# Hand-written drain of the last group in the pipelined GAT kernel: second-layer work on a spare PSUM pair, buffers reused from the x tiles, final layernorms shared between engines

A Trainium2 kernel in raw Bass, reviewed for correctness before it was run.

## The reference

~~~python
import numpy as np
import jax
import jax.numpy as jnp
def _softmax(x, axis=-1):
    return jax.nn.softmax(x, axis=axis)
def _gelu(x):
    return jax.nn.gelu(x, approximate=True)
def _silu(x):
    return jax.nn.silu(x)
def _sigmoid(x):
    return jax.nn.sigmoid(x)
def _layernorm(x, axis=-1, eps=1e-05):
    m = jnp.mean(x, axis=axis, keepdims=True)
    v = jnp.var(x, axis=axis, keepdims=True)
    return (x - m) / jnp.sqrt(v + eps)
def _scatter_add(tgt, idx, src, axis=0):
    return tgt.at[idx].add(src)
def _segment_sum(src, seg, n):
    return jax.ops.segment_sum(src, seg, n)
kernel_name = 'mk_adj_resnorm_d1_adj_r2_98479e'
def setup_inputs(seed: int=0):
    np.random.seed(seed)
    _w = jnp.asarray
    def _rec_inputs():
        import jax
        import jax.numpy as jnp
        _gk = jax.random.key(seed)
        x = 7.22e-05 + 1 * jax.random.normal(jax.random.fold_in(_gk, 1), (128, 64, 256), jnp.float32)
        _a = jax.random.bernoulli(jax.random.fold_in(_gk, 2), 0.125, (64, 64))
        adj = _a.astype(jnp.int32)
        return (x, adj)
    x, adj = _rec_inputs()
    def _L0_gnn_setup():
        import jax, jax.numpy as jnp
        import numpy as np
        LEAKY_ALPHA = 0.01
        NEG_INF = -1000000000.0
        LN_EPS = 1e-05
        def _gat_heads(x, adj, W, a):
            O = W.shape[-1]
            Wh = jnp.einsum('bnf,hfo->bhno', x, W)
            f1 = jnp.einsum('bhno,ho->bhn', Wh, a[:, :O])
            f2 = jnp.einsum('bhno,ho->bhn', Wh, a[:, O:])
            e = f1[:, :, :, None] + f2[:, :, None, :]
            e = jnp.where(e > 0, e, LEAKY_ALPHA * e)
            e = jnp.where(adj[None, None] > 0, e, NEG_INF)
            attn = jax.nn.softmax(e, axis=-1)
            return jnp.einsum('bhnm,bhmo->bhno', attn, Wh)
        key = jax.random.key(seed)
        ks = jax.random.split(key, 10)
        B, N, F_in, F_hid, H, F_out, D_ff = (8, 1024, 256, 256, 4, 256, 256)
        s = 0.05
        return {'enc_inputs': jax.random.normal(ks[0], (B, N, F_in), jnp.float32), 'adj': jax.random.randint(ks[1], (N, N), 0, 2, jnp.int32), 'W_heads': jax.random.normal(ks[2], (H, F_in, F_hid), jnp.float32) * s, 'a_heads': jax.random.normal(ks[3], (H, 2 * F_hid), jnp.float32) * s, 'W_out': jax.random.normal(ks[4], (H * F_hid, F_out), jnp.float32) * s, 'a_out': jax.random.normal(ks[5], (2 * F_out,), jnp.float32) * s, 'w1': jax.random.normal(ks[6], (F_out, D_ff), jnp.float32) * s, 'b1': jnp.zeros((D_ff,), jnp.float32), 'w2': jax.random.normal(ks[7], (D_ff, F_out), jnp.float32) * s, 'b2': jnp.zeros((F_out,), jnp.float32), 'ln_gamma': jnp.ones((F_out,), jnp.float32), 'ln_beta': jnp.zeros((F_out,), jnp.float32)}
    _L0_gnn_all = _L0_gnn_setup()
    _L0_gnn_in = {k: v for k, v in _L0_gnn_all.items() if k in ('W_heads', 'a_heads', 'W_out', 'a_out', 'w1', 'b1', 'w2', 'b2', 'ln_gamma', 'ln_beta')}
    del _L0_gnn_all
    return {'x': x, 'adj': adj, 'L0_gnn_W_heads': _L0_gnn_in['W_heads'], 'L0_gnn_a_heads': _L0_gnn_in['a_heads'], 'L0_gnn_W_out': _L0_gnn_in['W_out'], 'L0_gnn_a_out': _L0_gnn_in['a_out'], 'L0_gnn_w1': _L0_gnn_in['w1'], 'L0_gnn_b1': _L0_gnn_in['b1'], 'L0_gnn_w2': _L0_gnn_in['w2'], 'L0_gnn_b2': _L0_gnn_in['b2'], 'L0_gnn_ln_gamma': _L0_gnn_in['ln_gamma'], 'L0_gnn_ln_beta': _L0_gnn_in['ln_beta']}
def reference(x, adj, L0_gnn_W_heads, L0_gnn_a_heads, L0_gnn_W_out, L0_gnn_a_out, L0_gnn_w1, L0_gnn_b1, L0_gnn_w2, L0_gnn_b2, L0_gnn_ln_gamma, L0_gnn_ln_beta):
    import jax
    import jax.numpy as jnp
    def _L0_gnn_ref(enc_inputs, adj, W_heads, a_heads, W_out, a_out, w1, b1, w2, b2, ln_gamma, ln_beta):
        import jax, jax.numpy as jnp
        import numpy as np
        LEAKY_ALPHA = 0.01
        NEG_INF = -1000000000.0
        LN_EPS = 1e-05
        def _gat_heads(x, adj, W, a):
            O = W.shape[-1]
            Wh = jnp.einsum('bnf,hfo->bhno', x, W)
            f1 = jnp.einsum('bhno,ho->bhn', Wh, a[:, :O])
            f2 = jnp.einsum('bhno,ho->bhn', Wh, a[:, O:])
            e = f1[:, :, :, None] + f2[:, :, None, :]
            e = jnp.where(e > 0, e, LEAKY_ALPHA * e)
            e = jnp.where(adj[None, None] > 0, e, NEG_INF)
            attn = jax.nn.softmax(e, axis=-1)
            return jnp.einsum('bhnm,bhmo->bhno', attn, Wh)
        B, N, _ = enc_inputs.shape
        h = jax.nn.elu(_gat_heads(enc_inputs, adj, W_heads, a_heads))
        h = jnp.transpose(h, (0, 2, 1, 3)).reshape(B, N, -1)
        out = _gat_heads(h, adj, W_out[None], a_out[None])[:, 0]
        out = jax.nn.elu(out)
        ffn = jnp.maximum(out @ w1 + b1, 0.0) @ w2 + b2
        y = ffn + out
        mu = jnp.mean(y, axis=-1, keepdims=True)
        var = jnp.var(y, axis=-1, keepdims=True)
        return (y - mu) / jnp.sqrt(var + LN_EPS) * ln_gamma + ln_beta
    x = _layernorm(x + _L0_gnn_ref(x, adj, L0_gnn_W_heads, L0_gnn_a_heads, L0_gnn_W_out, L0_gnn_a_out, L0_gnn_w1, L0_gnn_b1, L0_gnn_w2, L0_gnn_b2, L0_gnn_ln_gamma, L0_gnn_ln_beta), axis=-1)
    return x
_drawn_inputs = setup_inputs
def setup_inputs(seed=0):
    import zlib
    import numpy as np
    out = dict(_drawn_inputs(seed))
    spreads = {'L0_gnn_b1': (0.0, 0.1),
     'L0_gnn_b2': (0.0, 0.1),
     'L0_gnn_ln_gamma': (1.0, 0.2),
     'L0_gnn_ln_beta': (0.0, 0.1)}
    factors = {}
    for name, (base, spread) in spreads.items():
        noise = np.random.default_rng([zlib.crc32(name.encode()), seed]).standard_normal(out[name].shape)
        drawn = base * np.exp(spread * noise) if base else spread * noise
        out[name] = jnp.asarray(drawn.astype(out[name].dtype))
    for name, factor in factors.items():
        out[name] = (out[name] * factor).astype(out[name].dtype)
    return out
~~~

## The kernel before

This version passed the check below.

Parts that the change does not touch are left out, as marked.

~~~python
from contextlib import ExitStack
import numpy as np
import concourse.bass as bass
from concourse import mybir
F32 = mybir.dt.float32
F32R = mybir.dt.float32r
BF16 = mybir.dt.bfloat16
I32 = mybir.dt.int32
ALU = mybir.AluOpType
ACT = mybir.ActivationFunctionType
X = mybir.AxisListType.X
P = 128
T = 4
BIG = float(2.0 ** 100)
ALPHA = 0.01
EPS = 1e-5
def build(nc, x, adj, W_heads, a_heads, W_out, a_out, w1, b1, w2, b2, ln_gamma, ln_beta, out):
    B, N, F = x.shape
    HD, _, O = W_heads.shape
    FT, OT = F // P, O // P
    KT = HD * OT
    GROUPS = B * N // (P * T)
    ROWS = P * T
    WC = O + 2
# ... lines 25 to 27 left out
    def graphs(g):
        return x[bass.ds(g * 2 * T, 2 * T)].rearrange("b m f -> m b f")
    def rows(ap, g):
        return ap[bass.ds(g * ROWS, ROWS), :].rearrange("(t p) f -> p t f", p=P)
    with ExitStack() as ctx:
        def sb(name, shape, dt=F32):
            return ctx.enter_context(nc.sbuf_tensor(name, [P] + shape, dt))[:]
        def sem(name):
            return ctx.enter_context(nc.semaphore(name))
# ... lines 37 to 81 left out
                        .rearrange("p (o n) -> p o n", o=OT) for i in range(2))
        spare = sb("spare", [1])
        st1, mv1 = sb("st1", [T, 6]), sb("mv1", [T, 2])
        rs1, nm1, ve1 = sb("rs1", [T]), sb("nm1", [T]), sb("ve1", [T])
        st2, mv2 = sb("st2", [T, 6]), sb("mv2", [T, 2])
        rs2, nm2, ve2 = sb("rs2", [T]), sb("nm2", [T]), sb("ve2", [T])
        yn = sb("yn", [T, O])
        xr = sb("xr", [T, F])
        xT_1 = o_full
        a_sb = score_work[:, 1:3].rearrange("p i (h w o) -> p (i h) w o", w=2, o=O)
        Wh_raw = [yn, o_full.rearrange("p o n -> p (o n)").rearrange("p (h o) -> p h o", h=HD)]
        Wo_raw = h_work[:, 0:KT * WC].rearrange("p (k c) -> p k c", c=WC)
        w12_raw = yn.rearrange("p (i k) o -> p i k o", i=2)
        ao_sb, b2_sb, b2_r = xr[:, 0:2], xr[:, 2], xr[:, 3]
        b2_p = sb("b2_p", [O], BF16)
        heavy = [ctx.enter_context(nc.psum_tensor(f"heavy{i}", [P, 2, 512], F32))[:] for i in range(2)]
        light = [ctx.enter_context(nc.psum_tensor(f"light{i}", [P, 2, 512], F32))[:] for i in range(2)]
        product = [heavy[i // 4].rearrange("p b (c o) -> p (b c) o", o=O)[:, i % 4] for i in range(8)]
        def tiles(ap, c):
            return ap.rearrange("p b (u c) -> p (b u) c", c=c)
        s_load_a, s_load = sem("s_load_a"), sem("s_load")
# ... lines 103 to 129 left out
        oh_done, ol_done = sem("oh_done"), sem("ol_done")
        h1_done, h1_relu = sem("h1_done"), sem("h1_relu")
        h1h_done, h1l_done = sem("h1h_done"), sem("h1l_done")
        ff_done = sem("ff_done")
        ln1, ln1_pow, ln1_norm = sem("ln1"), sem("ln1_pow"), sem("ln1_norm")
        xr_loaded, resid = sem("xr_loaded"), sem("resid")
        xr_beta, scaled = sem("xr_beta"), sem("scaled")
        ln2, ln2_pow, ln2_norm = sem("ln2"), sem("ln2_pow"), sem("ln2_norm")
        stored = sem("stored")
        block = ctx.enter_context(nc.Block())
        LAST = GROUPS - 1
        def has(g):
            return not isinstance(g, int) or 0 <= g <= LAST
        def later(g):
            return not isinstance(g, int) or g > 0
        def pt_place(g, u):
            return heavy[1] if isinstance(g, int) and g == 0 and u == 0 else light[u]
        def pt_half(copy, g, u):
            return copy(att1T[:, 2 * u:2 * u + 2].rearrange("p t h n -> p t (h n)"), pt_place(g, u))
        def spread(eng, i, f2):
            return eng.tensor_mul(diag[:, i].rearrange("p t h m -> p (t h) m"), ident64.unsqueeze(1).broadcast_to([P, T * HD, N]),
                                  f2.rearrange("p t h -> p (t h)").unsqueeze(2).broadcast_to([P, T * HD, N]))
        def att_low_part(eng):
            a = att1.rearrange("p t h d m -> p (t h) d m")
            return eng.tensor_sub(a[:, :, 1].bitcast(F32R), e1.rearrange("p t h m -> p (t h) m"), a[:, :, 0])
        def periods(eng, period):
            for p in range(3):
                period(p)
            with eng.Fori(3, GROUPS - 2) as p:
                period(p)
            for p in range(GROUPS - 2, GROUPS + 2):
                period(p)
        @block.sync
        def _(sp):
            sp.dma_start(a_sb, a_heads.rearrange("h (w o) -> h w o", w=2).partition_broadcast(P)).then_inc(s_load_a, 16)
            for ft in range(FT):
                sp.dma_start(Wh_raw[ft], W_heads[:, ft * P:(ft + 1) * P, :].rearrange("h p o -> p h o")).then_inc(s_load_w[ft], 16)
                sp.dma_start(x_sb[ft * N:(ft + 1) * N], graphs(0)).then_inc(x_loaded[ft], 16)
            for b in range(2):
                sp.dma_start(adj_sb[b * N:(b + 1) * N], adj).then_inc(s_adj, 16)
            sp.dma_start(ao_sb, a_out.rearrange("(w o) -> w o", w=2).partition_broadcast(P)).then_inc(s_load, 16)
            sp.dma_start(Wo_raw[:, :, 0:O], W_out.rearrange("(k p) o -> p k o", p=P)).then_inc(s_load, 16)
            sp.dma_start(b1_sb, b1.rearrange("(t p) -> p t", p=P), allow_slow_non_contiguous=True).then_inc(s_load, 16)
            for dst, src in ((b2_sb, b2), (gamma_sb, ln_gamma), (beta_sb, ln_beta)):
                sp.dma_start(dst, src.partition_broadcast(P)).then_inc(s_load, 16)
            sp.wait_ge(s_weights, 2)
            sp.wait_ge(s_front, 2)
            for i, w in enumerate((w1, w2)):
                sp.dma_start(w12_raw[:, i], w.rearrange("(k p) o -> p k o", p=P)).then_inc(s_load_w12, 16)
            def load_x(g):
                if not has(g):
                    return
                sp.wait_ge(xs_done, g)
                sp.wait_ge(xt_done, g)
                for d in range(2):
                    sp.dma_start(x_sb[d * N:(d + 1) * N], graphs(g)).then_inc(x_loaded[d], 16)
            def load_xr(g):
                if not has(g):
                    return
                if later(g):
                    sp.wait_ge(stored, 16 * g)
                else:
                    sp.wait_ge(s_b2, 1)
                sp.dma_start(xr, rows(x_rows, g)).then_inc(xr_loaded, 16)
            def store(g):
                if not has(g):
                    return
                sp.wait_ge(ln2_norm, g + 1)
                sp.dma_start(rows(out_rows, g), xr).then_inc(stored, 16)
            def period(p):
                load_x(p + 2)
                store(p - 2)
                load_xr(p - 1)
            load_x(1)
            periods(sp, period)
            sp.wait_ge(stored, 16 * GROUPS)
        @block.gpsimd
        def _(pool):
            g_ = nc.gpsimd
            g_.memset(ident, 0.0).then_inc(s_const, 1)
            pool.wait_ge(s_const, 1)
            g_.affine_select(out=ident, in_=ident, compare_op=ALU.not_equal, fill=1.0, base=0,
                             pattern=[[-1, P]], channel_multiplier=1).then_inc(s_const, 1)
            pool.wait_ge(s_front, 1)
            def low_part(lo, raw, hi, n):
                pool.wait_ge(s_wcopy, n)
                g_.tensor_sub(lo, raw, hi.bitcast(F32)).then_inc(s_weights, 1)
            def split_x(g):
                if not has(g):
                    return
                pool.wait_ge(xh_done, g + 1)
                g_.tensor_sub(x_lo, x_sb, x_hi.bitcast(F32)).then_inc(xs_done, 1)
            def att_low(g):
                if not has(g):
# ... lines 224 to 226 left out
            def spread_f2_high(g):
# ... lines 228 to 232 left out
                spread(g_, 0, f2_hi.bitcast(F32)).then_inc(diag_ready, 1)
            def spread_g2(g):
                if not has(g):
                    return
                if later(g):
                    pool.wait_ge(s2_done, g)
                for i, g2 in enumerate((g2_hi.bitcast(F32), g2_lo)):
                    pool.wait_ge(g12_out, 4 * g + 3 + i)
                    g_.tensor_mul(diag2[:, i], ident64.unsqueeze(1).broadcast_to([P, T, N]),
                                  g2.unsqueeze(2).broadcast_to([P, T, N])).then_inc(diag2_ready, 1)
            def h_low(g, h):
                if not has(g):
                    return
# ... lines 246 to 249 left out
                g_.tensor_sub(h_lo[:, h], h_full[h % 2], h_hi[:, h].bitcast(F32)).then_inc(hl_done, 1)
            def o_low(g):
                if not has(g):
                    return
                if later(g):
                    pool.wait_ge(ff_done, g)
                pool.wait_ge(o_elu, g + 1)
                pool.wait_ge(oh_done, g + 1)
                g_.tensor_sub(o_lo, o_full, o_hi.bitcast(F32)).then_inc(ol_done, 1)
            def inverse_root(g, ln, mv_eps, rs, done):
                if not has(g):
                    return
                pool.wait_ge(ln, 4 * g + 3)
                g_.tensor_tensor(rs, mv_eps, half, ALU.pow).then_inc(done, 1)
            def scale(g):
                if has(g):
                    pool.wait_ge(ln1_norm, g + 1)
                    g_.tensor_mul(yn, yn, gamma_sb.unsqueeze(1).broadcast_to([P, T, O])).then_inc(scaled, 1)
            def add_residual(g):
                if has(g):
                    pool.wait_ge(xr_beta, g + 1)
                    pool.wait_ge(scaled, g + 1)
                    g_.tensor_add(xr, yn, xr).then_inc(resid, 1)
            def period(p):
                scale(p - 2)
                h_low(p, 0)
# ... lines 276 to 289 left out
                low_part(W_lo[:, ft], Wh_raw[ft], W_hi[:, ft], ft + 1)
            spread_f2_high(0)
            split_x(0)
            low_part(w1_lo, w12_raw[:, 0], w1_hi, 3)
            low_part(w2_lo, w12_raw[:, 1], w2_hi, 4)
            spread_f2_high(1)
            low_part(Wo_lo, Wo_raw, Wo_hi, 5)
            split_x(1)
            periods(pool, period)
        @block.scalar
        def _(act):
            s_ = nc.scalar
            def copy(dst, src):
                return s_.activation(dst, src, ACT.Copy)
            for ft in range(FT):
                act.wait_ge(s_load_w[ft], 16)
                copy(W_hi[:, ft], Wh_raw[ft]).then_inc(s_wcopy, 1)
            def x_high(g):
                if not has(g):
# ... lines 309 to 311 left out
                for d in range(2):
                    act.wait_ge(x_loaded[d], 16 * (g + 1))
                copy(x_hi, x_sb).then_inc(xh_done, 1)
            def xt_copy(g):
                if not has(g):
                    return
                act.wait_ge(xt_done, g + 1)
                if isinstance(g, int) and g == 1:
                    act.wait_ge(s_weights, 2)
                    act.wait_ge(s_front, 2)
                    copy(xT_1, light[0]).then_inc(xt_out, 1)
                    return
                if later(g):
                    act.wait_ge(al_done, g)
                if has(g - 3):
                    act.wait_ge(sm2, 9 * (g - 3) + 9)
                copy(xT, light[0]).then_inc(xt_out, 1)
            def exp_1(g):
                if not has(g):
                    return
                act.wait_ge(sm1, 9 * g + 6)
                s_.activation(e1, e1, ACT.Exp).then_inc(exp1, 1)
            def att_high(g):
                if not has(g):
                    return
                act.wait_ge(sm1, 9 * g + 9)
                copy(att1.rearrange("p t h d m -> p (t h) d m")[:, :, 0].bitcast(F32R), e1.rearrange("p t h m -> p (t h) m")
                     ).then_inc(ah_done, 1)
            def exp_2(g):
                if not has(g):
                    return
                act.wait_ge(sm2, 9 * g + 6)
                s_.activation(e2, e2, ACT.Exp).then_inc(exp2, 1)
            def pt_copy(g, u):
                if not has(g):
                    return
                act.wait_ge(pt_done, 2 * g + 2 - u)
                if later(g):
                    act.wait_ge(y_done, 4 * g)
                pt_half(copy, g, u).then_inc(pt_out, 1)
            def y_high(g, t):
                if not has(g):
# ... lines 354 to 357 left out
                copy(Y_hi[:, :, :, t].rearrange("p f h n -> p (f h) n"),
                     heavy[t % 2].rearrange("p f (h n) -> p (f h) n", n=P)).then_inc(y_hi, 1)
            def h_exps(g, h):
                if not has(g):
                    return
                act.wait_ge(h_done, 4 * g + h + 1)
                if h > 1 or later(g):
                    act.wait_ge(hl_done, 4 * g + h - 1)
                s_.activation(h_full[h % 2], heavy[h % 2], ACT.Exp).then_inc(h_expd, 1)
            def h_high(g, h):
                if not has(g):
                    return
                act.wait_ge(h_elu, 4 * g + h + 1)
                if h == 0 and later(g):
                    act.wait_ge(w_done, 2 * g)
                copy(h_hi[:, h], h_full[h % 2]).then_inc(hh_done, 1)
            def w_high(g, u):
                if not has(g):
                    return
                act.wait_ge(w_done, 2 * g + u + 1)
                if u == 0 and later(g):
                    act.wait_ge(o_done, g)
                copy(wh_hi[:, 2 * u:2 * u + 2], heavy[u][:, :, 0:O]).then_inc(w_hi_s, 1)
            def pt2_high(g):
                if not has(g):
                    return
                act.wait_ge(pt2_done, g + 1)
                if later(g):
                    act.wait_ge(o_done, g)
                copy(att2T_hi.rearrange("p t n -> p (t n)"), light[1][:, 0]).then_inc(pt2_hi, 1)
            def o_exps(g):
                if not has(g):
                    return
                act.wait_ge(o_done, g + 1)
                if later(g):
                    act.wait_ge(ol_done, g)
                s_.activation(o_full, light[1], ACT.Exp).then_inc(o_expd, 1)
            def o_high(g):
                if not has(g):
                    return
                act.wait_ge(o_elu, g + 1)
                if later(g):
                    act.wait_ge(ff_done, g)
                copy(o_hi, o_full).then_inc(oh_done, 1)
            def h1_act(g):
                if not has(g):
                    return
                act.wait_ge(h1_done, g + 1)
                if later(g):
                    act.wait_ge(h1l_done, g)
                s_.activation(h1_full[:, 0], light[1][:, 0], ACT.Relu, bias=b1_sb[:, 0:1])
                s_.activation(h1_full[:, 1], light[1][:, 1], ACT.Relu, bias=b1_sb[:, 1:2]).then_inc(h1_relu, 1)
                act.wait_ge(h1_relu, g + 1)
                if later(g):
                    act.wait_ge(ff_done, g)
                copy(h1_hi, h1_full).then_inc(h1h_done, 1)
            def norm(dst, src, rs, nm, done):
                for t in range(T):
                    last = s_.activation(dst[:, t], src[:, t], ACT.Identity, bias=nm[:, t:t + 1], scale=rs[:, t:t + 1])
                last.then_inc(done, 1)
            def norm_1(g):
                if not has(g):
                    return
                act.wait_ge(ln1, 4 * g + 4)
                if later(g):
                    act.wait_ge(resid, g)
                norm(yn, tiles(light[1], O), rs1, nm1, ln1_norm)
            def norm_2(g):
                if not has(g):
                    return
                act.wait_ge(ln2, 4 * g + 4)
                norm(xr, xr, rs2, nm2, ln2_norm)
            def period(p):
                h_exps(p, 0)
                norm_1(p - 2)
# ... lines 433 to 463 left out
            act.wait_ge(s_load_w12, 16 * 2)
            copy(w1_hi, w12_raw[:, 0]).then_inc(s_wcopy, 1)
            copy(w2_hi, w12_raw[:, 1]).then_inc(s_wcopy, 1)
            exp_1(0)
            xt_copy(1)
            att_high(0)
            pt_copy(0, 1)
            act.wait_ge(s_wo, 2)
            copy(Wo_hi, Wo_raw).then_inc(s_wcopy, 1)
            for t in range(T):
                y_high(0, t)
            x_high(1)
            periods(act, period)
        @block.vector
        def _(dve):
            v_ = nc.vector
            setup = [0]
            def link(ins):
                setup[0] += 1
                ins.then_inc(s_setup, 1)
                dve.wait_ge(s_setup, setup[0])
            v_.memset(half, -0.5)
            v_.memset(ones_b, 1.0)
# ... lines 487 to 494 left out
            v_.tensor_copy(ident_b, ident)
            v_.tensor_add(ident64, ident[:, 0:N], ident[:, N:P]).then_inc(s_front, 1)
            dve.wait_ge(s_load_a, 16)
            for ft in range(FT):
                dve.wait_ge(s_load_w[ft], 16)
                for h in range(HD):
                    for w in range(2):
# ... lines 502 to 504 left out
                if ft == 0:
                    link(last)
            last.then_inc(s_front, 1)
            def mask():
                dve.wait_ge(s_adj, 16 * 2)
                link(v_.tensor_scalar(mask64, adj_sb, 0.0, BIG, ALU.is_gt, ALU.mult))
                v_.tensor_scalar(mask_b.rearrange("p u h m -> p (u h) m"), mask64.unsqueeze(1).broadcast_to([P, 2 * HD, N]),
                                 -BIG, None, ALU.add).then_inc(s_front, 1)
            def score_column(w):
                dve.wait_ge(s_load, 16 * 6)
                for k in range(KT):
# ... lines 516 to 518 left out
                    if k % 4 == 3 and k < KT - 1:
                        link(last)
                last.then_inc(s_wo, 1)
                if w == 0:
                    dve.wait_ge(s_wo, 1)
            def b2_parts():
                for i in range(3):
                    link(v_.tensor_copy(b2_p, b2_r if i else b2_sb))
                    last = v_.tensor_copy(b2_rows[32 * i:32 * i + 1], b2_p[32 * i:32 * i + 1])
                    if i < 2:
                        link(v_.tensor_sub(b2_r, b2_r if i else b2_sb, b2_p))
                last.then_inc(s_b2, 1)
            def f_copy(g):
                if not has(g):
# ... lines 533 to 549 left out
            def scores(g, done, sm, psum, own, e, mx, ml, read):
# ... lines 551 to 553 left out
                J = e.shape[1]
# ... lines 555 to 561 left out
                dve.wait_ge(sm, 9 * g + 3)
                v_.scalar_tensor_tensor(ml, mx, ALPHA, mx, ALU.mult, ALU.max).then_inc(sm, 1)
                dve.wait_ge(sm, 9 * g + 5)
                v_.tensor_sub(e, e, ml.unsqueeze(2).broadcast_to([P, J, N])).then_inc(sm, 1)
            def softmax(g, exp, sm, e, z, att, transposed, n):
                dve.wait_ge(exp, g + 1)
                J = e.shape[1]
# ... lines 569 to 576 left out
                for s, c in halves:
                    last = v_.tensor_mul(att[s, :, c], e[s], z[s].unsqueeze(2).broadcast_to([s.stop - s.start, J, N]))
                last.then_inc(sm, 1)
            def flat(ap):
                return ap.rearrange("p t h m -> p (t h) m")
# ... lines 582 to 587 left out
            def softmax_1(g):
                if has(g):
                    softmax(g, exp1, sm1, flat(e1), row(z1), flat(e1), pt_done, 2)
            def scores_2(g):
                if has(g):
                    scores(g, s2_done, sm2, light[0][:, 0, 0:T * N].rearrange("p (t m) -> p t m", m=N),
                           g12[:, :, 0:1].rearrange("p t c -> p (t c)"), e2, mx2, ml2, exp2)
            def softmax_2(g):
                if has(g):
                    softmax(g, exp2, sm2, e2, z2, att2, pt2_done, 1)
            def y_low(g, t):
# ... lines 599 to 604 left out
                v_.tensor_sub(lo, heavy[t % 2].rearrange("p f (h n) -> p (f h) n", n=P), hi.bitcast(F32)
                              ).then_inc(y_lo, 1)
            def h_finish(g, h):
                if not has(g):
                    return
                dve.wait_ge(h_expd, 4 * g + h + 1)
                full = h_full[h % 2]
                v_.tensor_scalar(full, full, 1.0, -1.0, ALU.min, ALU.add).then_inc(h_min, 1)
                dve.wait_ge(h_min, 4 * g + h + 1)
                v_.tensor_max(full, heavy[h % 2], full).then_inc(h_elu, 1)
            def w_low(g, u):
                if not has(g):
                    return
# ... lines 618 to 620 left out
                t = slice(2 * u, 2 * u + 2)
                v_.tensor_sub(wh_lo[:, t], heavy[u][:, :, 0:O], wh_hi[:, t].bitcast(F32)).then_inc(w_lo_s, 1)
                v_.tensor_copy(g12[:, t], heavy[u][:, :, O:WC]).then_inc(g12_out, 1)
                if u == 1:
                    g2 = g12[:, :, 1:2].rearrange("p t c -> p (t c)")
# ... lines 626 to 628 left out
                    v_.tensor_copy(g2_hi, g2).then_inc(g12_out, 1)
                    dve.wait_ge(g12_out, 4 * g + 3)
                    v_.tensor_sub(g2_lo, g2, g2_hi.bitcast(F32)).then_inc(g12_out, 1)
            def pt2_low(g):
                if not has(g):
                    return
                dve.wait_ge(pt2_hi, g + 1)
                if later(g):
                    dve.wait_ge(o_done, g)
                v_.tensor_sub(att2T_lo.rearrange("p t n -> p (t n)"), light[1][:, 0],
                              att2T_hi.rearrange("p t n -> p (t n)").bitcast(F32)).then_inc(pt2_lo, 1)
            def o_min1(g):
                if has(g):
                    dve.wait_ge(o_expd, g + 1)
                    v_.tensor_scalar(o_full, o_full, 1.0, -1.0, ALU.min, ALU.add).then_inc(o_min, 1)
            def o_max(g):
                if has(g):
                    dve.wait_ge(o_min, g + 1)
                    v_.tensor_max(o_full, light[1], o_full).then_inc(o_elu, 1)
            def h1_low(g):
                if not has(g):
                    return
                dve.wait_ge(h1h_done, g + 1)
                if later(g):
                    dve.wait_ge(ff_done, g)
                v_.tensor_sub(h1_lo, h1_full, h1_hi.bitcast(F32)).then_inc(h1l_done, 1)
            def stats(g, ln, src, st, mv, ve):
                for t in range(T):
                    last = v_.bn_stats(st[:, t], src[:, t])
                last.then_inc(ln, 1)
                dve.wait_ge(ln, 4 * g + 1)
                v_.memset(spare, 0.0)
                for t in range(T):
                    last = v_.bn_aggr(mv[:, t], st[:, t])
                last.then_inc(ln, 1)
                dve.wait_ge(ln, 4 * g + 2)
                v_.tensor_scalar(ve.unsqueeze(2), mv[:, :, 1:2], EPS, None, ALU.add).then_inc(ln, 1)
            def shift(g, ln, pw, mv, rs, nm):
                dve.wait_ge(pw, g + 1)
                v_.scalar_tensor_tensor(nm.unsqueeze(2), mv[:, :, 0:1], -1.0, rs.unsqueeze(2), ALU.mult, ALU.mult
                                        ).then_inc(ln, 1)
            def stats_1(g):
                if has(g):
                    dve.wait_ge(ff_done, g + 1)
                    if later(g):
                        dve.wait_ge(ln1_norm, g)
                    stats(g, ln1, tiles(light[1], O), st1, mv1, ve1)
            def shift_1(g):
                if has(g):
                    shift(g, ln1, ln1_pow, mv1, rs1, nm1)
            def add_beta(g):
                if has(g):
                    dve.wait_ge(xr_loaded, 16 * (g + 1))
                    v_.tensor_add(xr, xr, beta_sb.unsqueeze(1).broadcast_to([P, T, O])).then_inc(xr_beta, 1)
            def stats_2(g):
                if has(g):
                    dve.wait_ge(resid, g + 1)
                    if later(g):
                        dve.wait_ge(ln2_norm, g)
                    stats(g, ln2, xr, st2, mv2, ve2)
            def shift_2(g):
                if has(g):
                    shift(g, ln2, ln2_pow, mv2, rs2, nm2)
            def period(p):
                shift_1(p - 2)
                h_finish(p, 0)
                if isinstance(p, int) and p == 0:
                    softmax_1(1)
                scores_2(p - 1)
# ... lines 698 to 729 left out
            dve.wait_ge(ah_done, 1)
            att_low_part(v_).then_inc(al_done, 1)
            score_column(1)
            dve.wait_ge(pt_done, 2)
            pt_half(v_.tensor_copy, 0, 0).then_inc(pt_out, 1)
            for t in range(T):
                y_low(0, t)
            scores_1(1)
            periods(dve, period)
        @block.tensor
        def _(pe):
            mm = nc.tensor.matmul
            def three(out_, pairs, first=True, last=True):
                n = len(pairs)
                for i, ((ahi, alo), (bhi, blo)) in enumerate(pairs):
                    mm(out_, ahi, bhi, start=first and i == 0, stop=False)
                    mm(out_, ahi, blo, start=False, stop=False)
                    ins = mm(out_, alo, bhi, start=False, stop=last and i == n - 1)
                return ins
            pe.wait_ge(s_front, 1)
            def x_transpose(g):
# ... lines 751 to 758 left out
                for b in range(2 * T):
                    for ft in range(FT):
                        ins = nc.tensor.transpose(light[0][:, ft, b * N:(b + 1) * N], x_sb[0:N, b, ft * P:(ft + 1) * P],
                                                  ident[0:N, 0:N])
                ins.then_inc(xt_done, 1)
            def score_terms(g):
                if not has(g):
# ... lines 766 to 770 left out
                for t in range(T):
                    for ft in range(FT):
                        ins = mm(light[0][:, 0, t * 2 * HD:(t + 1) * 2 * HD], xt[:, ft, t * P:(t + 1) * P],
                                 score_w[:, ft].rearrange("p w h -> p (w h)"), start=ft == 0, stop=ft == FT - 1)
                ins.then_inc(f_done, 1)
            def score_spread(g):
                if not has(g):
# ... lines 778 to 781 left out
                for u in range(2):
                    mm(light[0][:, u], ident_b, mask_b.rearrange("p u h m -> p (u h m)"), start=True, stop=False)
                    for i in range(2):
                        ins = mm(light[0][:, u], block_ones, diag[:, i, 2 * u:2 * u + 2].rearrange("p t h m -> p (t h m)"),
                                 start=False, stop=i == 1)
                ins.then_inc(s_done, 1)
            def att_transpose(g, u):
                if not has(g):
# ... lines 790 to 796 left out
                for t in range(2 * u, 2 * u + 2):
                    for h in range(HD):
                        ins = nc.tensor.transpose(pt_place(g, u)[:, t - 2 * u, h * P:(h + 1) * P],
                                                  att1[:, t, h].rearrange("p d m -> p (d m)"), ident)
                ins.then_inc(pt_done, 1)
            def attend(g, t):
                if not has(g):
                    return
                pe.wait_ge(xs_done, g + 1)
                pe.wait_ge(pt_out, 2 * g + 2)
                if t < 2:
# ... lines 808 to 813 left out
                for ft in range(FT):
                    for b in range(2):
                        n = slice(b * N, (b + 1) * N)
                        ps = heavy[t % 2][:, ft].rearrange("p (h n) -> p h n", n=P)[:, :, n]
                        for i, xs in enumerate((x_hi, x_lo)):
                            ins = mm(ps, xs[:, 2 * t + b, ft * P:(ft + 1) * P], att1T[:, t, :, n], start=i == 0, stop=i == 1)
                ins.then_inc(y_done, 1)
            def head(g, h):
                if not has(g):
                    return
# ... lines 824 to 830 left out
                for ot in range(OT):
                    o = slice(ot * P, (ot + 1) * P)
                    ins = three(heavy[h % 2][:, ot],
                                [((W_hi[:, ft, h, o], W_lo[:, ft, h, o]),
                                  (Y_hi[:, ft, h].rearrange("p t n -> p (t n)"), Y_lo[:, ft, h].rearrange("p t n -> p (t n)")))
                                 for ft in range(FT)])
                ins.then_inc(h_done, 1)
            def project(g, u):
                if not has(g):
                    return
# ... lines 841 to 846 left out
                for t in range(2 * u, 2 * u + 2):
                    n = slice(t * P, (t + 1) * P)
                    for h in range(HD):
                        if t == 0 and h == HD - 1:
                            pe.wait_ge(hl_done, 4 * g + 4)
                        ins = three(heavy[u][:, t - 2 * u, 0:WC],
                                    [((h_hi[:, h, ot, n], h_lo[:, h, ot, n]), (Wo_hi[:, h * OT + ot], Wo_lo[:, h * OT + ot]))
                                     for ot in range(OT)], first=h == 0, last=h == HD - 1)
                ins.then_inc(w_done, 1)
            def score_spread_2(g):
                if not has(g):
                    return
# ... lines 859 to 863 left out
                for i in range(2):
                    ins = mm(ps, block_ones, diag2[:, i].rearrange("p t m -> p (t m)"), start=False, stop=i == 1)
                ins.then_inc(s2_done, 1)
            def att2_transpose(g):
                if not has(g):
                    return
                pe.wait_ge(sm2, 9 * g + 9)
                if has(g + 2):
                    pe.wait_ge(pt_out, 2 * g + 5)
                elif later(g):
                    pe.wait_ge(ln1_norm, g)
                for t in range(T):
                    ins = nc.tensor.transpose(light[1][:, 0, t * P:(t + 1) * P], att2[:, t], ident)
                ins.then_inc(pt2_done, 1)
            def attend_2(g):
                if not has(g):
                    return
                pe.wait_ge(pt2_lo, g + 1)
                pe.wait_ge(w_lo_s, 2 * g + 2)
                for t in range(T):
                    n = slice(t * P, (t + 1) * P)
                    for ot in range(OT):
                        o = slice(ot * P, (ot + 1) * P)
                        ins = three(light[1][:, ot, n], [((wh_hi[:, t, o], wh_lo[:, t, o]), (att2T_hi[:, t], att2T_lo[:, t]))])
                ins.then_inc(o_done, 1)
            def ffn_in(g):
                if not has(g):
                    return
                pe.wait_ge(ol_done, g + 1)
                for ft in range(OT):
                    f = slice(ft * P, (ft + 1) * P)
                    ins = three(light[1][:, ft], [((w1_hi[:, ot, f], w1_lo[:, ot, f]), (o_hi[:, ot], o_lo[:, ot]))
                                                  for ot in range(OT)])
                ins.then_inc(h1_done, 1)
            def ffn_out(g):
                if not has(g):
                    return
                pe.wait_ge(h1l_done, g + 1)
                ps = tiles(light[1], O)
                for t in range(T):
                    n = slice(t * P, (t + 1) * P)
                    mm(ps[:, t], ones_b, b2_rows, start=True, stop=False)
                    three(ps[:, t], [((h1_hi[:, ft, n], h1_lo[:, ft, n]), (w2_hi[:, ft], w2_lo[:, ft])) for ft in range(OT)],
                          first=False, last=False)
                    for ot in range(OT):
                        o = slice(ot * P, (ot + 1) * P)
                        mm(ps[:, t, o], o_hi[:, ot, n], ident_r, start=False, stop=False)
                        ins = mm(ps[:, t, o], o_lo[:, ot, n], ident_r, start=False, stop=ot == OT - 1)
                ins.then_inc(ff_done, 1)
            def period(p):
                if isinstance(p, int) and p == 0:
                    pe.wait_ge(s_weights, 5)
                if isinstance(p, int) and p == 1:
                    pe.wait_ge(s_b2, 1)
                head(p, 0)
                score_spread_2(p - 1)
                head(p, 1)
# ... lines 921 to 941 left out
            score_terms(1)
            att_transpose(0, 1)
            att_transpose(0, 0)
            attend(0, 0)
            attend(0, 1)
            score_spread(1)
            attend(0, 2)
            attend(0, 3)
            periods(pe, period)
INPUTS = ["x", "adj", "L0_gnn_W_heads", "L0_gnn_a_heads", "L0_gnn_W_out", "L0_gnn_a_out", "L0_gnn_w1", "L0_gnn_b1",
          "L0_gnn_w2", "L0_gnn_b2", "L0_gnn_ln_gamma", "L0_gnn_ln_beta"]
def kernel(**inputs):
    import numpy as _np
    import concourse.bacc as _bacc
    from concourse import mybir as _mybir
    from concourse.bass_utils import run_bass_kernel_spmd as _run
    nc = _bacc.Bacc("TRN2", target_bir_lowering=False, num_devices=1)
    arrays, args = {}, []
    for name in INPUTS:
        a = _np.ascontiguousarray(inputs[name])
        arrays[f"in_{name}"] = a
        args.append(nc.dram_tensor(f"in_{name}", a.shape, _mybir.dt.from_np(a.dtype), kind="ExternalInput").ap())
    shape = inputs["x"].shape
    args.append(nc.dram_tensor("out_0", shape, _mybir.dt.float32, kind="ExternalOutput").ap())
# ... lines 966 to 968 left out
~~~

## The change

The software pipeline used to drain through generic periods in which most engines sat idle. The change stops the generic periods at `GROUPS - 2` and writes out the last one per engine, so that group 15's second attention layer and feed-forward overlap group 14's tail. To let both be in flight, group 15 uses `heavy[1]` instead of `light[1]`, keeps its split activations in the finished `x_hi`/`x_lo`, and holds residual and scaled rows in `x_sb`. The last normalisation folds the mean, gamma and residual into fused Vector instructions, and the final scaling and store are split into two halves over Scalar and Vector.

~~~diff
--- before.py
+++ after.py
@@ -87,8 +87,10 @@
         rs2, nm2, ve2 = sb("rs2", [T]), sb("nm2", [T]), sb("ve2", [T])
         yn = sb("yn", [T, O])
         xr = sb("xr", [T, F])
         xT_1 = o_full
+        xr_last, yn_last = x_sb[:, 0:T], x_sb[:, T:2 * T]
+        o_parts_last = [v[:, 0:T].rearrange("p t f -> p (t f)").rearrange("p (o n) -> p o n", o=OT) for v in (x_hi, x_lo)]
         a_sb = score_work[:, 1:3].rearrange("p i (h w o) -> p (i h) w o", w=2, o=O)
         Wh_raw = [yn, o_full.rearrange("p o n -> p (o n)").rearrange("p (h o) -> p h o", h=HD)]
         Wo_raw = h_work[:, 0:KT * WC].rearrange("p (k c) -> p k c", c=WC)
         w12_raw = yn.rearrange("p (i k) o -> p i k o", i=2)
@@ -135,14 +137,25 @@
         xr_loaded, resid = sem("xr_loaded"), sem("resid")
         xr_beta, scaled = sem("xr_beta"), sem("scaled")
         ln2, ln2_pow, ln2_norm = sem("ln2"), sem("ln2_pow"), sem("ln2_norm")
         stored = sem("stored")
+        xr_last_loaded, stored_last = sem("xr_last_loaded"), sem("stored_last")
+        ln2_norm_a, ln2_norm_b = sem("ln2_norm_a"), sem("ln2_norm_b")
+        ln1_scaled = sem("ln1_scaled")
         block = ctx.enter_context(nc.Block())
         LAST = GROUPS - 1
         def has(g):
             return not isinstance(g, int) or 0 <= g <= LAST
         def later(g):
             return not isinstance(g, int) or g > 0
+        def is_last(g):
+            return isinstance(g, int) and g == LAST
+        def back(g):
+            return heavy[1] if is_last(g) else light[1]
+        def o_parts(g):
+            return o_parts_last if is_last(g) else (o_hi, o_lo)
+        def residual_place(g):
+            return xr_last if is_last(g) else xr
         def pt_place(g, u):
             return heavy[1] if isinstance(g, int) and g == 0 and u == 0 else light[u]
         def pt_half(copy, g, u):
             return copy(att1T[:, 2 * u:2 * u + 2].rearrange("p t h n -> p t (h n)"), pt_place(g, u))
@@ -156,10 +169,9 @@
             for p in range(3):
                 period(p)
             with eng.Fori(3, GROUPS - 2) as p:
                 period(p)
-            for p in range(GROUPS - 2, GROUPS + 2):
-                period(p)
+            period(GROUPS - 2)
         @block.sync
         def _(sp):
             sp.dma_start(a_sb, a_heads.rearrange("h (w o) -> h w o", w=2).partition_broadcast(P)).then_inc(s_load_a, 16)
             for ft in range(FT):
@@ -185,25 +197,41 @@
                     sp.dma_start(x_sb[d * N:(d + 1) * N], graphs(g)).then_inc(x_loaded[d], 16)
             def load_xr(g):
                 if not has(g):
                     return
+                if is_last(g):
+                    sp.wait_ge(xs_done, g + 1)
+                    sp.wait_ge(xt_done, g + 1)
+                    sp.dma_start(xr_last, rows(x_rows, g)).then_inc(xr_last_loaded, 16)
+                    return
                 if later(g):
                     sp.wait_ge(stored, 16 * g)
                 else:
                     sp.wait_ge(s_b2, 1)
                 sp.dma_start(xr, rows(x_rows, g)).then_inc(xr_loaded, 16)
             def store(g):
                 if not has(g):
+                    return
+                if is_last(g):
+                    for n, (a, b) in zip((ln2_norm_a, ln2_norm_b), ((0, T // 2), (T // 2, T))):
+                        sp.wait_ge(n, 1)
+                        sp.dma_start(rows(out_rows, g)[:, a:b], xr_last[:, a:b]).then_inc(stored_last, 16)
                     return
                 sp.wait_ge(ln2_norm, g + 1)
                 sp.dma_start(rows(out_rows, g), xr).then_inc(stored, 16)
             def period(p):
                 load_x(p + 2)
                 store(p - 2)
                 load_xr(p - 1)
+                if is_last(p):
+                    load_xr(p)
             load_x(1)
             periods(sp, period)
-            sp.wait_ge(stored, 16 * GROUPS)
+            period(LAST)
+            store(LAST - 1)
+            store(LAST)
+            sp.wait_ge(stored, 16 * LAST)
+            sp.wait_ge(stored_last, 16 * 2)
         @block.gpsimd
         def _(pool):
             g_ = nc.gpsimd
             g_.memset(ident, 0.0).then_inc(s_const, 1)
@@ -295,8 +323,24 @@
             spread_f2_high(1)
             low_part(Wo_lo, Wo_raw, Wo_hi, 5)
             split_x(1)
             periods(pool, period)
+            g = LAST
+            scale(g - 2)
+            h_low(g, 0)
+            h_low(g, 1)
+            add_residual(g - 2)
+            h_low(g, 2)
+            h_low(g, 3)
+            o_low(g - 1)
+            inverse_root(g - 2, ln2, ve2, rs2, ln2_pow)
+            spread_g2(g)
+            inverse_root(g - 1, ln1, ve1, rs1, ln1_pow)
+            scale(g - 1)
+            add_residual(g - 1)
+            inverse_root(g - 1, ln2, ve2, rs2, ln2_pow)
+            inverse_root(g, ln1, ve1, rs1, ln1_pow)
+            inverse_root(g, ln2, ve2, rs2, ln2_pow)
         @block.scalar
         def _(act):
             s_ = nc.scalar
             def copy(dst, src):
@@ -383,31 +427,31 @@
                     return
                 act.wait_ge(pt2_done, g + 1)
                 if later(g):
                     act.wait_ge(o_done, g)
-                copy(att2T_hi.rearrange("p t n -> p (t n)"), light[1][:, 0]).then_inc(pt2_hi, 1)
+                copy(att2T_hi.rearrange("p t n -> p (t n)"), back(g)[:, 0]).then_inc(pt2_hi, 1)
             def o_exps(g):
                 if not has(g):
                     return
                 act.wait_ge(o_done, g + 1)
                 if later(g):
-                    act.wait_ge(ol_done, g)
-                s_.activation(o_full, light[1], ACT.Exp).then_inc(o_expd, 1)
+                    act.wait_ge(h1l_done, g)
+                s_.activation(o_full, back(g), ACT.Exp).then_inc(o_expd, 1)
             def o_high(g):
                 if not has(g):
                     return
                 act.wait_ge(o_elu, g + 1)
-                if later(g):
+                if later(g) and not is_last(g):
                     act.wait_ge(ff_done, g)
-                copy(o_hi, o_full).then_inc(oh_done, 1)
+                copy(o_parts(g)[0], o_full).then_inc(oh_done, 1)
             def h1_act(g):
                 if not has(g):
                     return
                 act.wait_ge(h1_done, g + 1)
                 if later(g):
                     act.wait_ge(h1l_done, g)
-                s_.activation(h1_full[:, 0], light[1][:, 0], ACT.Relu, bias=b1_sb[:, 0:1])
-                s_.activation(h1_full[:, 1], light[1][:, 1], ACT.Relu, bias=b1_sb[:, 1:2]).then_inc(h1_relu, 1)
+                s_.activation(h1_full[:, 0], back(g)[:, 0], ACT.Relu, bias=b1_sb[:, 0:1])
+                s_.activation(h1_full[:, 1], back(g)[:, 1], ACT.Relu, bias=b1_sb[:, 1:2]).then_inc(h1_relu, 1)
                 act.wait_ge(h1_relu, g + 1)
                 if later(g):
                     act.wait_ge(ff_done, g)
                 copy(h1_hi, h1_full).then_inc(h1h_done, 1)
@@ -473,8 +517,37 @@
             for t in range(T):
                 y_high(0, t)
             x_high(1)
             periods(act, period)
+            g = LAST
+            h_exps(g, 0)
+            norm_1(g - 2)
+            h_exps(g, 1)
+            h_high(g, 0)
+            exp_2(g - 1)
+            h_high(g, 1)
+            h_exps(g, 2)
+            pt2_high(g - 1)
+            h_exps(g, 3)
+            h_high(g, 2)
+            h_high(g, 3)
+            o_exps(g - 1)
+            o_high(g - 1)
+            w_high(g, 0)
+            norm_2(g - 2)
+            w_high(g, 1)
+            h1_act(g - 1)
+            exp_2(g)
+            pt2_high(g)
+            o_exps(g)
+            o_high(g)
+            h1_act(g)
+            norm_1(g - 1)
+            norm_2(g - 1)
+            act.wait_ge(ln2, 4 * g + 4)
+            for t in range(T // 2):
+                last = s_.activation(xr_last[:, t], xr_last[:, t], ACT.Identity, bias=nm2[:, t:t + 1], scale=rs2[:, t:t + 1])
+            last.then_inc(ln2_norm_a, 1)
         @block.vector
         def _(dve):
             v_ = nc.vector
             setup = [0]
@@ -634,18 +707,18 @@
                     return
                 dve.wait_ge(pt2_hi, g + 1)
                 if later(g):
                     dve.wait_ge(o_done, g)
-                v_.tensor_sub(att2T_lo.rearrange("p t n -> p (t n)"), light[1][:, 0],
+                v_.tensor_sub(att2T_lo.rearrange("p t n -> p (t n)"), back(g)[:, 0],
                               att2T_hi.rearrange("p t n -> p (t n)").bitcast(F32)).then_inc(pt2_lo, 1)
             def o_min1(g):
                 if has(g):
                     dve.wait_ge(o_expd, g + 1)
                     v_.tensor_scalar(o_full, o_full, 1.0, -1.0, ALU.min, ALU.add).then_inc(o_min, 1)
             def o_max(g):
                 if has(g):
                     dve.wait_ge(o_min, g + 1)
-                    v_.tensor_max(o_full, light[1], o_full).then_inc(o_elu, 1)
+                    v_.tensor_max(o_full, back(g), o_full).then_inc(o_elu, 1)
             def h1_low(g):
                 if not has(g):
                     return
                 dve.wait_ge(h1h_done, g + 1)
@@ -671,22 +744,26 @@
                 if has(g):
                     dve.wait_ge(ff_done, g + 1)
                     if later(g):
                         dve.wait_ge(ln1_norm, g)
-                    stats(g, ln1, tiles(light[1], O), st1, mv1, ve1)
+                    stats(g, ln1, tiles(back(g), O), st1, mv1, ve1)
             def shift_1(g):
                 if has(g):
                     shift(g, ln1, ln1_pow, mv1, rs1, nm1)
             def add_beta(g):
                 if has(g):
-                    dve.wait_ge(xr_loaded, 16 * (g + 1))
-                    v_.tensor_add(xr, xr, beta_sb.unsqueeze(1).broadcast_to([P, T, O])).then_inc(xr_beta, 1)
+                    if is_last(g):
+                        dve.wait_ge(xr_last_loaded, 16)
+                    else:
+                        dve.wait_ge(xr_loaded, 16 * (g + 1))
+                    place = residual_place(g)
+                    v_.tensor_add(place, place, beta_sb.unsqueeze(1).broadcast_to([P, T, O])).then_inc(xr_beta, 1)
             def stats_2(g):
                 if has(g):
                     dve.wait_ge(resid, g + 1)
                     if later(g):
                         dve.wait_ge(ln2_norm, g)
-                    stats(g, ln2, xr, st2, mv2, ve2)
+                    stats(g, ln2, residual_place(g), st2, mv2, ve2)
             def shift_2(g):
                 if has(g):
                     shift(g, ln2, ln2_pow, mv2, rs2, nm2)
             def period(p):
@@ -735,8 +812,57 @@
             for t in range(T):
                 y_low(0, t)
             scores_1(1)
             periods(dve, period)
+            g = LAST
+            shift_1(g - 2)
+            h_finish(g, 0)
+            scores_2(g - 1)
+            h_finish(g, 1)
+            softmax_2(g - 1)
+            add_beta(g - 2)
+            h_finish(g, 2)
+            pt2_low(g - 1)
+            h_finish(g, 3)
+            o_min1(g - 1)
+            o_max(g - 1)
+            stats_2(g - 2)
+            w_low(g, 0)
+            shift_2(g - 2)
+            w_low(g, 1)
+            scores_2(g)
+            h1_low(g - 1)
+            softmax_2(g)
+            pt2_low(g)
+            o_min1(g)
+            o_max(g)
+            o_hi_last, o_lo_last = o_parts_last
+            dve.wait_ge(oh_done, g + 1)
+            v_.tensor_sub(o_lo_last, o_full, o_hi_last.bitcast(F32)).then_inc(ol_done, 1)
+            stats_1(g - 1)
+            shift_1(g - 1)
+            add_beta(g - 1)
+            add_beta(g)
+            h1_low(g)
+            stats_2(g - 1)
+            shift_2(g - 1)
+            stats_1(g)
+            src = tiles(back(g), O)
+            for t in range(T):
+                last = v_.scalar_tensor_tensor(yn_last[:, t], src[:, t], mv1[:, t, 0:1], gamma_sb, ALU.subtract, ALU.mult)
+            last.then_inc(ln1_scaled, 1)
+            dve.wait_ge(ln1_scaled, 1)
+            dve.wait_ge(xr_beta, g + 1)
+            dve.wait_ge(ln1_pow, g + 1)
+            for t in range(T):
+                last = v_.scalar_tensor_tensor(xr_last[:, t], yn_last[:, t], rs1[:, t:t + 1], xr_last[:, t], ALU.mult, ALU.add)
+            last.then_inc(resid, 1)
+            stats_2(g)
+            shift_2(g)
+            dve.wait_ge(ln2, 4 * g + 4)
+            for t in range(T // 2, T):
+                last = v_.tensor_scalar(xr_last[:, t], xr_last[:, t], rs2[:, t:t + 1], nm2[:, t:t + 1], ALU.mult, ALU.add)
+            last.then_inc(ln2_norm_b, 1)
         @block.tensor
         def _(pe):
             mm = nc.tensor.matmul
             def three(out_, pairs, first=True, last=True):
@@ -869,12 +995,12 @@
                     return
                 pe.wait_ge(sm2, 9 * g + 9)
                 if has(g + 2):
                     pe.wait_ge(pt_out, 2 * g + 5)
-                elif later(g):
+                elif not is_last(g):
                     pe.wait_ge(ln1_norm, g)
                 for t in range(T):
-                    ins = nc.tensor.transpose(light[1][:, 0, t * P:(t + 1) * P], att2[:, t], ident)
+                    ins = nc.tensor.transpose(back(g)[:, 0, t * P:(t + 1) * P], att2[:, t], ident)
                 ins.then_inc(pt2_done, 1)
             def attend_2(g):
                 if not has(g):
                     return
@@ -883,33 +1009,35 @@
                 for t in range(T):
                     n = slice(t * P, (t + 1) * P)
                     for ot in range(OT):
                         o = slice(ot * P, (ot + 1) * P)
-                        ins = three(light[1][:, ot, n], [((wh_hi[:, t, o], wh_lo[:, t, o]), (att2T_hi[:, t], att2T_lo[:, t]))])
+                        ins = three(back(g)[:, ot, n], [((wh_hi[:, t, o], wh_lo[:, t, o]), (att2T_hi[:, t], att2T_lo[:, t]))])
                 ins.then_inc(o_done, 1)
             def ffn_in(g):
                 if not has(g):
                     return
                 pe.wait_ge(ol_done, g + 1)
+                hi, lo = o_parts(g)
                 for ft in range(OT):
                     f = slice(ft * P, (ft + 1) * P)
-                    ins = three(light[1][:, ft], [((w1_hi[:, ot, f], w1_lo[:, ot, f]), (o_hi[:, ot], o_lo[:, ot]))
-                                                  for ot in range(OT)])
+                    ins = three(back(g)[:, ft], [((w1_hi[:, ot, f], w1_lo[:, ot, f]), (hi[:, ot], lo[:, ot]))
+                                                 for ot in range(OT)])
                 ins.then_inc(h1_done, 1)
             def ffn_out(g):
                 if not has(g):
                     return
                 pe.wait_ge(h1l_done, g + 1)
-                ps = tiles(light[1], O)
+                ps = tiles(back(g), O)
+                hi, lo = o_parts(g)
                 for t in range(T):
                     n = slice(t * P, (t + 1) * P)
                     mm(ps[:, t], ones_b, b2_rows, start=True, stop=False)
                     three(ps[:, t], [((h1_hi[:, ft, n], h1_lo[:, ft, n]), (w2_hi[:, ft], w2_lo[:, ft])) for ft in range(OT)],
                           first=False, last=False)
                     for ot in range(OT):
                         o = slice(ot * P, (ot + 1) * P)
-                        mm(ps[:, t, o], o_hi[:, ot, n], ident_r, start=False, stop=False)
-                        ins = mm(ps[:, t, o], o_lo[:, ot, n], ident_r, start=False, stop=ot == OT - 1)
+                        mm(ps[:, t, o], hi[:, ot, n], ident_r, start=False, stop=False)
+                        ins = mm(ps[:, t, o], lo[:, ot, n], ident_r, start=False, stop=ot == OT - 1)
                 ins.then_inc(ff_done, 1)
             def period(p):
                 if isinstance(p, int) and p == 0:
                     pe.wait_ge(s_weights, 5)
@@ -947,8 +1075,25 @@
             score_spread(1)
             attend(0, 2)
             attend(0, 3)
             periods(pe, period)
+            g = LAST
+            head(g, 0)
+            score_spread_2(g - 1)
+            head(g, 1)
+            head(g, 2)
+            head(g, 3)
+            att2_transpose(g - 1)
+            attend_2(g - 1)
+            project(g, 0)
+            project(g, 1)
+            ffn_in(g - 1)
+            score_spread_2(g)
+            att2_transpose(g)
+            attend_2(g)
+            ffn_out(g - 1)
+            ffn_in(g)
+            ffn_out(g)
 INPUTS = ["x", "adj", "L0_gnn_W_heads", "L0_gnn_a_heads", "L0_gnn_W_out", "L0_gnn_a_out", "L0_gnn_w1", "L0_gnn_b1",
           "L0_gnn_w2", "L0_gnn_b2", "L0_gnn_ln_gamma", "L0_gnn_ln_beta"]
 def kernel(**inputs):
     import numpy as _np
~~~

## The check

The check is the build for the chip, then a run in the instruction-level simulator with its race detector on. The run must end, and the outputs must be finite and agree with the reference within bounds. The ways it can end:

A. it passes
B. a data race: two accesses to the same memory (SBUF, PSUM or DRAM) that nothing orders, a PSUM bank conflict among them
C. a semaphore race: a wait that different increments can meet, or an increment or clear that is not ordered with a wait and can change what the wait sees
D. deadlock or hang: instructions wait on each other for ever, whether the build finds the cycle, the simulator stops, or the run times out
E. NaN or inf turns up in an output or on the way
F. wrong values: finite, but they differ from the reference by more than the check allows
G. a read of memory that was never written or still holds another tile's data, or an access out of bounds
H. the build refuses the kernel: no space, an operand or instruction that the hardware rules do not allow, or a check of the builder such as low-precision accumulation
I. the chip stops the program with an error

## The review, before the run

Sizes: GROUPS = 16 and LAST = 15. The generic periods now cover 0..14, and each engine's tail handles the rest of groups 13, 14 and 15.

**x_sb as xr_last/yn_last.** The old readers are `x_high`, `split_x` and the PE transposes. `load_xr(15)` waits `xs_done` 16 (Pool had waited `xh_done`) and `xt_done` 16. `load_x(16)` is cut by `has`. `yn_last` is written after `ff_done` 16, behind every reader. Safe.

**x_hi/x_lo as o_parts_last.** The last reader is `attend(15)` in period 14. `o_high(15)` waits `o_elu` 16, which follows `o_done` 16 from the same in-order PE. Vector writes the low part after `oh_done` 16. Dropping the `ff_done` wait is right, since group 14 still owns `o_hi`/`o_lo`. The shape is 4·256 = 2·512.

**heavy[1].** The earlier users are `project(15,1)`, then `w_high` and `w_low`. `att2_transpose(15)` waits `sm2` 144, raised by Vector after `w_low(15,1)`. From there `pt2_lo`, `ol_done` and `h1l_done` order each overwrite after the ACT and DVE reads. Group 14 stays on `light[1]`, in other banks. `att2_transpose(14)` still waits `ln1_norm` 14.

**o_full.** `o_exps` now waits `h1l_done` g instead of `ol_done` g. That is at least as strong, because `h1_low(g-1)` follows `ffn_in(g-1)`, which waited `ol_done`. It also covers `h1_full` if that shares the bytes.

**Semaphores with two producers.**
- `ol_done` gets 15 increments from Pool and the 16th from Vector. Vector's comes after `o_exps(15)`, hence after `ffn_in(14)` consumed 15.
- `resid` likewise: Vector's 16th follows `stats_2(14)`, which waited 15.

**Counts.**
- `ln1` reaches 60 with `shift_1(14)` and 63 with `stats_1(15)`, and Pool waits 63. Nobody waits 64.
- `ln2` reaches 64, as both final halves require.
- `ln2_norm` ends at 15; `stats_2(15)` and `store(14)` want 15.
- `stored` ends at 240 = `16 * LAST`, and `stored_last` at 32.
- `xr_beta` is 15, then 16, in Vector order.

**Small tiles.** `rs1` for group 15 is written after `ln1` 63, and `stats_1(15)` had waited `ln1_norm` 15, so ACT is done with group 14's scales. The same holds for `rs2`/`nm2` through `ln2_norm` 15. `mv1` as a pointer scalar follows the wait on `4*g + 2`. `yn_last` is guarded by `ln1_scaled`.

**Deadlock walk.**
- PE `ffn_out(14)` needs `h1_low(14)`, which Vector runs before `softmax_2(15)`.
- `h1_low(14)` needs ACT `h1_act(14)`, placed before `exp_2(15)`.
- `h1_act(14)` needs `ffn_in(14)`, which precedes `score_spread_2(15)` on PE.
- ACT `norm_1(14)` sits after `h1_act(15)`. That needs `ffn_in(15)`, which needs the Vector low part issued before `stats_1(14)`.
- Pool `spread_g2(15)` needs only `w_low(15,1)` and earlier work.
- `pt2_high(14)` precedes `h_exps(15,3)`, but `head(15,3)` needs only `h_finish(15,1)`.

No cycle found.

**Numerics.** (y − mean)·gamma·rs + (x + beta) equals the old chain. The second layernorm is unchanged, half on ACT and half on DVE over disjoint `t`.

**Operands.** The first fused instruction has one PSUM input. Pointer scalars are all [P, 1] fp32. No SBUF is added, and there are five more semaphores.

**Least trusted place.** Part of the SBUF layout is not shown, and it evidently contains shared views. Group 15's `att2T_hi`/`att2T_lo`, `e2` and `att2` are now written before `ffn_out(14)` reads `h1_hi`/`h1_lo`. If those share bytes, the old PE order protected them and the new one does not. The added `h1l_done` wait suggests that sharing was examined. A hidden wait tied to the old order is a smaller worry, as the group indices are unchanged.

Chances: A 72, B 11, C 4, D 5, E 1, F 4, G 1, H 2, I 0.

Forecast: A

## The result

The version passed the check.

## Which parts matter

Each of these was run through the same check:

- the change without its part at lines 189 to 299 (from `if later(g):`) of the kernel before: deadlocked ("DeadlockException: Deadlock detected! / simulate(): machine quiescent with 8 timeline(s) still parked — deadlock: /   core 0 I-1708: parked on SemWait { wait: SyncWait { sync_type: semaphore, id: 133, ant_name: Some("h_expd"), wait_mode: sem_ge_imm, wait_value: Some(63), wait_reg: None }, receive_overhead_ns: 7 }")
- the change without its part at lines 387 to 409 (from `copy(att2T_hi.rearrange("p t n -> p (t n)"), light[1][:, 0]).then_inc(`) of the kernel before: failed with a data race ("PsumBankConflict: PSUM bank conflict (core 0): Activation READ(light1) and the earlier PE WRITE(light1) both use PSUM bank 6, partitions 0-31, and nothing orders them: the earlier instruction is PE instruction #4865 and engine Activation is only synchronized with PE instructions through #4860. Two engines may not access one 2048-byte PSUM bank within the same 32-partition quadrant at the same time, reads included and whether or not their bytes overlap (here partitions 0-127 on PE and 0-127 on Activation): the bank is one single-ported RAM per partition a")
- the change without its part at lines 681 to 876 (from `dve.wait_ge(xr_loaded, 16 * (g + 1))`) of the kernel before: deadlocked ("DeadlockException: Deadlock detected! / simulate(): machine quiescent with 41 timeline(s) still parked — deadlock: /   core 0 I-139: parked on SemWait { wait: SyncWait { sync_type: semaphore, id: 169, ant_name: Some("ln2_norm"), wait_mode: sem_ge_imm, wait_value: Some(14), wait_reg: None }, receive_overhead_ns: 0 }")

## Why

**The numbers.** GROUPS is 128·64/512 = 16, so `period(GROUPS - 2)` ends the generic schedule at 14 and the per-engine tails hold the rest.

**The tails are needed.** Two runs show this, one for Pool (undone together with Sync) and one for Vector; the tails of ACT and PE were not undone.
- With lines 189 to 299 undone, Sync and Pool lose their tails. The message names `h_expd` at 63 = 4·15 + 2 + 1, which matches Vector at `h_finish(15, 2)`. That increment comes from `h_exps(15, 2)` on ACT, which first waits `hl_done` 61. Fifteen groups give 60, and `h_low(15, 0)` is in the missing Pool tail.
- With lines 681 to 876 undone, the Vector tail is gone, and `att2_transpose` is back to its old wait and to `light[1]`. The message names `ln2_norm` at 14, which matches Sync at `store(13)`. `norm_2(13)` on ACT would raise it, but that waits `ln2` 56, from the missing `shift_2(13)`.

**PSUM for group 15.** `return heavy[1] if is_last(g) else light[1]` keeps group 15 off the banks group 14 still uses. PE issues `attend_2(15)` and then `ffn_out(14)`, which writes `light[1]`. With the ACT lines put back to `light[1]`, and with them the old waits and `o_hi` in `o_exps` and `o_high`, the run stopped on Activation READ(light1) against PE WRITE(light1) in bank 6. This fits `o_exps(15)`, released by `o_done` 16 while PE goes straight on into `ffn_out(14)`; the message does not name the calls. In the real version `o_exps(15)` reads banks that PE next rewrites in `ffn_in(15)`, after `ol_done` 16.

**The dropped wait in `att2_transpose`.** `elif not is_last(g):` removes the wait on `ln1_norm` 15 for group 15. ACT raises that value in `norm_1(14)`, which stands after `pt2_high(15)` in its order, and `pt2_high(15)` waits `pt2_done` 16 from this very transpose. Keeping the wait would close a cycle (not run by itself). The banks stay safe without it: `sm2` 144 comes from Vector after `w_low(15, 1)`, and `att2_transpose` of the earlier groups writes the other pair.

**Split activations.** `o_high(15)` no longer waits `ff_done` 15, so it may run while `ffn_out(14)` reads `o_hi`. That is harmless because `o_parts(g)` gives group 15 the space of `x_hi` and `x_lo`, last read by `attend`, earlier on PE than the `o_done` 16 that leads to `o_elu` 16. Dropping the wait without moving the buffer would be a race (not run).

**Residual loads.** Groups 14 and 15 load back to back in Sync's last period, on `xr_loaded` and `xr_last_loaded`. The Trainium skill's "DMA: Bandwidth & Descriptors" says two transfers in flight on one semaphore can satisfy a wait early. Both final stores share `stored_last`, but the only wait is for the full 32.

**Changed producers.** `ol_done` and `resid` get their sixteenth increment from Vector, each after the fifteenth has been consumed: `ffn_in(14)` precedes `attend_2(15)` on PE, and `stats_2(14)` waits `resid` 15.

**Numbers kept.** (y − mean)·gamma·rs + (x + beta) is the old expression reordered. `mv1` is guarded by the wait on `ln1` 62 inside `stats` and `rs1` by `ln1_pow` 16; for group 15 Pool overwrites `rs1` only after `ln1` 63.

**Not settled.** The three runs undo large parts, so no single wait is shown to be needed. Whether `h1l_done` in `o_exps` had to replace `ol_done` is not shown: for group 15 the printed order (`ffn_in(14)` before `attend_2(15)` on PE, `h1_low(14)` before `pt2_low(15)` on Vector) already implies both through `o_done` 16, and for the other groups it depends on orders and a layout that are not printed.

## On a chip

The pass covers ordering and values in the model; it does not show that the new drain saves time or that rounding agrees on a chip. The last normalisation is now half `s_.activation(..., ACT.Identity, ...)`, whose scale and bias the Trainium skill's "ScalarE: Activation LUTs" calls one fused multiply-add, and half `v_.tensor_scalar(..., ALU.mult, ALU.add)`, for whose rounding nothing shown speaks.

## The review in hindsight

The forecast of A was right. The deciding step was the walk over orders: "`h1_act(14)` needs `ffn_in(14)`, which precedes `score_spread_2(15)` on PE", together with placing `norm_1(14)` after `h1_act(15)`. Two of the runs with parts undone deadlock and the third is a bank conflict, so the tails and the `heavy[1]` move were the right places to spend effort.

Two real gaps remain. On `att2_transpose(15)` the review said what protects `heavy[1]`, but not why the old wait on `ln1_norm` 15 had to go; ACT's order, with `norm_1(14)` after `pt2_high(15)`, shows that keeping it would be a cycle. And "`head(15,3)` needs only `h_finish(15,1)`" is stated as fact although the waits of `head` are not printed; it should have been marked as an assumption. The worry about shared SBUF views was reasonable and did not come true in the run.

## What to carry to other kernels

When the end of a software pipeline is rewritten by hand, write out every engine's tail in order and count each wait against increments that still exist; leaving out the tails of one or two engines deadlocked here. When part of the last trip moves to other PSUM banks, every reader and writer of the moved values must move with it: moving only some of them gave a bank conflict. When two loads come to be in flight together, give each its own semaphore, or wait only for the full sum.
